# A change to a kernel

A Trainium2 kernel in raw Bass for eight cores. Each change is traced through the code before it is run; then its result is given, and at the end why.

## The inputs

The reference program's inputs, by name, type and shape, before any split over the cores:

~~~text
L0_attn_x: float32 [8, 2048, 1024]
L0_attn_ln_g: float32 [1024]
L0_attn_ln_b: float32 [1024]
L0_attn_Wx: float32 [1024, 1024]
L0_attn_Ww: float32 [1024, 1024]
L0_attn_bw: float32 [1024]
L0_attn_Wk: float32 [1024, 1024]
L0_attn_Wv: float32 [1024, 1024]
L0_attn_Wr: float32 [1024, 1024]
L0_attn_Wo: float32 [1024, 1024]
L0_ffn_ln_gamma: float32 [1024]
L0_ffn_ln_beta: float32 [1024]
L0_ffn_fc1_q: int32 [1024, 4096]
L0_ffn_fc1_scales: float32 [8, 4096]
L0_ffn_fc1_bias: float32 [4096]
L0_ffn_fc2_q: int32 [4096, 1024]
L0_ffn_fc2_scales: float32 [32, 1024]
L0_ffn_fc2_bias: float32 [1024]
~~~

## The kernel

This version passes the check below. Parts that the changes do not touch are left out, as marked.

~~~python
import itertools
import numpy as np
import ml_dtypes
from contextlib import ExitStack
import concourse.bass as bass
import concourse.mybir as mybir
from concourse.bass_utils import run_bass_kernel_spmd
F32 = mybir.dt.float32
F16 = mybir.dt.float16
BF16 = mybir.dt.bfloat16
I32 = mybir.dt.int32
AF = mybir.ActivationFunctionType
ALU = mybir.AluOpType
D = 1024
NH = 16
L = 128
W = 32
NSUB = 4
EPS = 1e-5
KSL = 8
T = 2048
NCH = T // L
K1_C = 64
R_C = 192
DEL_C = 320
EPS_C = 321
ES_C = 322
NE = 324
EST = 324
def build_constants():
    ind = np.triu(np.ones((L, L), np.float32))
    U = np.zeros((L, NE), np.float32)
# ... lines 33 to 43 left out
PRE = [("K", i) for i in range(8)] + [("Z", i) for i in range(2)] + [("R", i) for i in range(2)]
def slot_fill(s):
# ... lines 46 to 49 left out
    blks = [("V", 2 * s), ("V", 2 * s + 1)]
    if 0 < s and s + 1 < NCH:
        blks += [("Z", 2 * s + 2), ("Z", 2 * s + 3)]
    if s == 1:
        blks += [("R", 6), ("R", 7)]
    if 1 < s and p < NCH // 2:
        blks += [("K" if s % 2 == 0 else "R", 4 * p + j) for j in range(4)]
    return [blks[i:i + 1] for i in range(8)]
FILL = [slot_fill(s) for s in range(NCH)]
NF = 4
for _i in range(NF):
    FILL[NCH - 1][3 + _i] = [("F", _i)]
LEAD = [[("O", 2 * s - 2), ("O", 2 * s - 1)] if s else [("R", 2)] for s in range(NCH)]
ORDER = list(PRE)
for _s in range(NCH):
    ORDER += LEAD[_s]
    ORDER += [blk for pt in FILL[_s] for blk in pt]
ORDER += [("O", 2 * NCH - 2), ("O", 2 * NCH - 1)]
BLK_N = {blk: n for n, blk in enumerate(ORDER)}
NPB = 4
NW0 = 27
NDQ = 48
NQ2E = NDQ - 32
XT = [[s + 4] if s + 4 < NCH else [] for s in range(NCH)]
DQ_T = list(range(16, 48)) + list(range(16))
NST = 32
DQ_N = [0, 2, 2] + [3] * 8 + [2, 2, 6, 5, 5]
DQ = [list(range(sum(DQ_N[:s]), sum(DQ_N[:s + 1]))) for s in range(NCH)]
def build():
    nc = bass.Bass("TRN2", target_bir_lowering=False,
                   dynamic_dma_scratch_size=2048)
    ctx = ExitStack()
    def din(name, shape, dt=F32):
        return nc.dram_tensor(name, shape, dt, kind="ExternalInput").ap()
    x = din("x", [T, D])
    cols = din("cols", [128, 128])
    bw = din("bw", [D])
    WxT, Ww = din("WxT", [D, D]), din("Ww", [D, D])
    Wk, Wv, Wr, Wo = (din(n, [D, D]) for n in ("Wk", "Wv", "Wr", "Wo"))
    q1, s1 = din("q1", [D, 4096], I32), din("s1", [8, 4096])
    q2, s2, b2f = din("q2", [4096, D], I32), din("s2", [32, D]), din("b2f", [D])
    c_U = din("c_U", [L, NE], F16)
    c_MSK = din("c_MSK", [L, 128], BF16)
    out = nc.dram_tensor("out", [T, D], F32, kind="ExternalOutput").ap()
    def dram(name, shape, dt):
        return nc.dram_tensor(name, shape, dt, kind="Internal").ap()
    u_d = dram("u_d", [T, D], F32)
    xn2_d = dram("xn2_d", [T, D], BF16)
    w1_d = dram("w1_d", [128, 32 * D], BF16)
    w2_d = dram("w2_d", [128, 32 * D], BF16)
    s1b_d = dram("s1b_d", [8, 4096], BF16)
    s2b_d = dram("s2b_d", [32, D], BF16)
    ARENA = (nc.sbuf_bytes_remaining - 64) & ~31
    arena = nc.alloc_sbuf_tensor("arena", [128, ARENA], mybir.dt.uint8)
    abase = nc.lookup_mloc(arena).addr
    at = [abase]
    def sb(name, shape, dt):
        o = at[0]
        at[0] = (o + int(np.prod(shape[1:])) * mybir.dt.size(dt) + 31) & ~31
        assert at[0] <= abase + ARENA, (name, at[0] - abase)
        return nc.alloc_sbuf_tensor_at(name, shape, dt, offset=o)
    colt = sb("colt", [128, 128], F32)
# ... lines 112 to 130 left out
    sc2 = sb("sc2", [128, D], BF16)
# ... lines 132 to 145 left out
    at[0] = max(at[0], hbase + 28672)
# ... lines 147 to 159 left out
    S = [sb(f"S{i}", [128, 512], BF16) for i in range(2)]
# ... lines 161 to 167 left out
    dqi = [sb(f"dqi{i}", [128, D], I32) for i in range(3)]
    obase = at[0]
    sc1 = sb("sc1", [128, 4 * D], BF16)
    rbase = at[0]
    xr = [sb(f"xr{i}", [128, D], F32) for i in range(3)]
    xn2b = [sb(f"xn2b{i}", [128, D], BF16) for i in range(2)]
    NRA, NRB = 6, 6
    at[0] = ebase
    wsa = [sb(f"wsa{i}", [128, D], F32) for i in range(NRA)]
    assert at[0] <= eend
    at[0] = qbase
    wsb = [sb(f"wsb{i}", [128, D], F32) for i in range(3)]
    at[0] = rbase
    wsb += [sb(f"wsb{i + 3}", [128, D], F32) for i in range(3)]
    xq = [nc.alloc_sbuf_tensor_at(f"xq{i}", [128, D], F32, offset=nc.lookup_mloc(rfm[i]).addr)
          for i in range(2)]
    at[0] = wbase
    fw1 = sb("fw1", [128, 32 * D], BF16)
    assert at[0] == hbase
    fh = sb("fh", [128, 32 * 512], BF16)
    assert at[0] <= xbase
    at[0] = xbase
    fxn2 = [sb("fxn20", [128, KSL * 512], BF16)]
    assert at[0] == dbase
    fw2 = sb("fw2", [128, 32 * D], BF16)
    fu = [sb("fu0", [128, D], F32)]
    assert at[0] <= dend
    at[0] = qbase
    fxn2.append(sb("fxn21", [128, KSL * 512], BF16))
    b2h = sb("b2h", [128, D], F32)
    assert at[0] == obase
    fo = [sb(f"fo{i}", [128, D], F32) for i in range(2)]
    assert at[0] == rbase
    ft = [sb(f"ft{i}", [128, D], F32) for i in range(2)]
    fu += [sb(f"fu{i}", [128, D], F32) for i in range(1, 3)]
    at[0] = obase
    q2i = dqi + [sb(f"q2i{i}", [128, D], I32) for i in range(2)]
    NQ2 = 5
    up = nc.alloc_psum_tensor("up", [128, 1024], F32).ap()
    op = nc.alloc_psum_tensor("op", [128, 512], F32).ap()
    pb = [nc.alloc_psum_tensor(f"pb{i}", [128, 512], F32).ap() for i in range(NPB)]
    tb = nc.alloc_psum_tensor("tb", [128, 512], F32).ap()
    tbb = tb.bitcast(BF16)
    mbanks = [up[:, 0:512], up[:, 512:1024], op, tb] + pb
    f1b = [up[:, 0:512], up[:, 512:1024], op]
    def sem(name):
        return ctx.enter_context(nc.semaphore(name))
    d_c0, d_const, d_bw, d_scl = sem("d_c0"), sem("d_const"), sem("d_bw"), sem("d_scl")
    d_wa = [sem(f"d_wa{i}") for i in range(NRA)]
    d_wb = [sem(f"d_wb{i}") for i in range(NRB)]
    s_init, s_bw = sem("s_init"), sem("s_bw")
    s_ck, s_cw, s_cp = sem("s_ck"), sem("s_cw"), sem("s_cp")
    s_Mmm, s_Mev = sem("s_Mmm"), sem("s_Mev")
    d_x = [sem("d_x0"), sem("d_x1")]
    d_xq = [sem("d_xq0"), sem("d_xq1")]
    s_b1, s_v1, s_p1, s_xn, s_tx, s_xnf = (sem("s_b1"), sem("s_v1"), sem("s_p1"),
                                           sem("s_xn"), sem("s_tx"), sem("s_xnf"))
    s_mm = {kd: sem(f"s_mm{kd}") for kd in "ZKRVO"}
    s_za, s_ze, s_zl, s_sp = sem("s_za"), sem("s_ze"), sem("s_zl"), sem("s_sp")
    s_re, s_rl, s_r, s_k, s_v = sem("s_re"), sem("s_rl"), sem("s_r"), sem("s_k"), sem("s_v")
    s_Emm, s_E, s_kt, s_rt, s_r0 = (sem("s_Emm"), sem("s_E"), sem("s_kt"), sem("s_rt"),
                                    sem("s_r0"))
    s_P, s_pe, s_PV, s_y = sem("s_P"), sem("s_pe"), sem("s_PV"), sem("s_y")
    s_sa, s_Sa, s_Sd, s_S = sem("s_sa"), sem("s_Sa"), sem("s_Sd"), sem("s_S")
    d_xt, d_kh = sem("d_xt"), sem("d_kh")
    d_xr = [sem(f"d_xr{i}") for i in range(3)]
    d_u = [sem(f"d_u{i}") for i in range(3)]
    d_n = [sem("d_n0"), sem("d_n1")]
    s_b2, s_v2, s_p2, s_u, s_b3, s_v3, s_p3 = (sem("s_b2"), sem("s_v2"), sem("s_p2"), sem("s_u"),
                                               sem("s_b3"), sem("s_v3"), sem("s_p3"))
    s_x2 = sem("s_x2")
    d_dqi = [sem(f"d_dqi{i}") for i in range(3)]
    d_sc = sem("d_sc")
    d_q2 = [sem(f"d_q2{i}") for i in range(NQ2)]
    d_dqw = [sem("d_dqw0"), sem("d_dqw1")]
    s_dq = sem("s_dq")
    d_w1 = [sem(f"d_w1{i}") for i in range(4)]
    d_w2 = [sem(f"d_w2{i}") for i in range(4)]
    d_b2 = sem("d_b2")
    d_fx = [sem(f"d_fx{i}") for i in range(2)]
    d_mi = [sem(f"d_mi{j}") for j in range(3)]
    d_o = [sem("d_o0"), sem("d_o1")]
    s_b2h, s_fx, s_f1, s_silu, s_f2 = (sem("s_b2h"), sem("s_fx"), sem("s_f1"),
                                       sem("s_silu"), sem("s_f2"))
    s_xp, s_t, s_bn, s_mv, s_rs = sem("s_xp"), sem("s_t"), sem("s_bn"), sem("s_mv"), sem("s_rs")
    s_id, s_out = sem("s_id"), sem("s_out")
    s_free = {"Z": s_sp, "K": s_k, "R": s_re, "V": s_v, "O": s_u, "F": s_silu}
    s_mm["F"] = s_f1
    def tx_bank(c):
        return op.bitcast(BF16) if c in (1, 3) else tbb
    def x_home(c):
        if c in (2, 3):
            return xq[c - 2], 1, d_xq[c - 2]
        return xb[c % 2], (c // 2 if c >= 4 else 1), d_x[c % 2]
    def sync_prog(e):
        def x_load(c):
            dst, _, done = x_home(c)
            if c >= 4:
                e.wait_ge(s_xn, 1 + (c - 4) if c < 6 else c - 1)
            e.dma_start(out=dst[:, :], in_=x[L * c:L * (c + 1), :]).then_inc(done, 16)
        def wk_load(n):
            if n >= NRA:
                e.wait_ge(s_ck, n - NRA + 1)
            e.dma_start(out=wsa[n % NRA][:, :],
                        in_=Wk[128 * n:128 * (n + 1), :]).then_inc(d_wa[n % NRA], 16)
        def ww_load(n):
            h, j = n // 4, n % 4
            r = 8 + n
            if r - NRA < 8:
                e.wait_ge(s_ck, r - NRA + 1)
            else:
                e.wait_ge(s_cw, r - NRA - 7)
            e.dma_start(out=wsa[r % NRA][:, :].rearrange("q (a f) -> q a f", a=2),
                        in_=Ww[256 * j:256 * (j + 1), 512 * h:512 * (h + 1)].rearrange(
                            "(a q) f -> q a f", q=128)).then_inc(d_wa[r % NRA], 16)
        def wb_load(n):
            if n >= NRB:
                e.wait_ge(s_cp, n - NRB + 1)
            src = (WxT, Wr, Wv, Wo)[n // 8]
            e.dma_start(out=wsb[n % NRB][:, :],
                        in_=src[128 * (n % 8):128 * (n % 8 + 1), :]).then_inc(d_wb[n % NRB], 16)
# ... lines 289 to 291 left out
        for n in range(3):
            wk_load(n)
        x_load(2)
        wk_load(3)
        x_load(3)
        for n in range(4, 8):
            wk_load(n)
# ... lines 299 to 305 left out
        for n in range(4, 8):
            ww_load(n)
        for dst, src in ((cU, c_U), (msk, c_MSK)):
            e.dma_start(out=dst[:, :], in_=src).then_inc(d_const, 16)
        for n in range(8, 16):
            wb_load(n)
        x_load(4)
        for n in range(16, 24):
            wb_load(n)
        x_load(5)
        for n in range(24, 32):
            wb_load(n)
        k_transpose(e, 0)
        e.wait_ge(s_cp, 28)
        xr_load(e, 0)
        e.wait_ge(d_scl, 32)
        e.dma_start(out=sc1[:, :], in_=s1b_d.unsqueeze(1).broadcast_to(
            [8, 16, 4096])).then_inc(d_sc, 16)
        e.dma_start(out=sc2[:, :], in_=s2b_d.unsqueeze(1).broadcast_to(
            [32, 4, D])).then_inc(d_sc, 16)
        for s in range(NCH):
            for c in XT[s]:
                if s:
                    xn_transpose(e, c)
            if s == 0:
                e.wait_ge(s_cp, 32)
                for t in range(3):
                    dq_load(e, t)
            else:
                xr_load(e, s)
            if s + 6 < NCH:
                x_load(s + 6)
            if s == 14:
                e.wait_ge(s_mm["R"], 32)
                e.wait_ge(s_mm["V"], 28)
                e.wait_ge(d_n[0], 16 * 2)
                e.wait_ge(d_n[1], 16 * 2)
                fx_load(e, 0)
            if 0 < s < NCH - 1:
                k_transpose(e, s)
            for t in DQ[s][:1]:
                dq_store(e, t)
            if s >= 2:
                attn_stores(e, s - 2)
            for t in DQ[s][1:]:
                dq_store(e, t)
            if s == 15:
                e.wait_ge(s_mm["Z"], 32)
                w1_load(e, 2)
        sync_ffn(e)
    def xr_load(e, s):
        if s >= 3:
            e.wait_ge(d_u[s % 3], 16 * (s // 3))
        e.dma_start(out=xr[s % 3][:, :],
                    in_=x[L * s:L * (s + 1), :]).then_inc(d_xr[s % 3], 16)
    def xn_transpose(e, c):
        p, t0 = c // 2, 128 * (c % 2)
        e.wait_ge(s_xn, c + 1)
        if p >= 3:
            e.wait_ge(s_mm["V"], 4 * (p - 2))
        e.dma_start_transpose(out=xn_fm[p % 3][:, :, t0:t0 + 128],
                              in_=xn_tm[:, :]).then_inc(d_xt, 16)
    def k_transpose(e, c):
        e.wait_ge(s_kt, 4 * (c + 1))
        if c:
            e.wait_ge(s_sa, c)
        e.dma_start_transpose(out=khtm[:, :].rearrange("q (k f) -> q k f", k=KSL),
                              in_=kt3[:, :, :].rearrange("q k t -> q (k t)")).then_inc(d_kh, 16)
    def attn_stores(e, c):
        e.wait_ge(s_u, 2 * (c + 1))
        e.dma_start(out=u_d[L * c:L * (c + 1), :], in_=xr[c % 3][:, :]).then_inc(d_u[c % 3], 16)
        e.wait_ge(s_x2, c + 1)
        e.dma_start(out=xn2_d[L * c:L * (c + 1), :],
                    in_=xn2b[c % 2][:, :]).then_inc(d_n[c % 2], 16)
    def dq_load(e, n):
        t = DQ_T[n]
        if t < 32:
            blk, j = t // 8, t % 8
            src = q1[128 * j:128 * (j + 1), 1024 * blk:1024 * (blk + 1)]
        else:
            src = q2[128 * (t - 32):128 * (t - 31), :]
        e.dma_start(out=dqi[n % 3][:, :], in_=src).then_inc(d_dqi[n % 3], 16)
    def dq_store(e, n):
        t = DQ_T[n]
        e.wait_ge(s_dq, n + 1)
        if n < NST:
            dst = w1_d if t < 32 else w2_d
            e.dma_start(out=dst[:, D * (t % 32):D * (t % 32 + 1)],
                        in_=dqw[n % 2][:, :]).then_inc(d_dqw[n % 2], 16)
        if n + 3 < NDQ:
            dq_load(e, n + 3)
    def fx_load(e, g):
        e.dma_start_transpose(out=fxn2[g % 2][:, :].rearrange("q (k t) -> q k t", k=KSL),
                              in_=xn2_d[512 * g:512 * (g + 1), :]).then_inc(d_fx[g % 2], 16)
    def w1_load(e, b):
        for t in range(2):
            e.wait_ge(d_dqw[t], 16 * 4 * (b - 1))
        e.dma_start(out=fw1[:, 8192 * b:8192 * (b + 1)],
                    in_=w1_d[:, 8192 * b:8192 * (b + 1)]).then_inc(d_w1[b], 16)
    def q2_load(e, m):
        e.dma_start(out=q2i[m % NQ2][:, :],
                    in_=q2[128 * (NQ2E + m):128 * (NQ2E + m + 1), :]).then_inc(d_q2[m % NQ2], 16)
    def u_load(e, c):
        e.dma_start(out=fu[c % 3][:, :],
                    in_=u_d[L * c:L * (c + 1), :]).then_inc(d_mi[c % 3], 16)
    def sync_ffn(e):
        e.wait_ge(s_mm["V"], 32)
        w1_load(e, 3)
        attn_stores(e, NCH - 2)
        for m in range(NQ2):
            q2_load(e, m)
        e.wait_ge(s_sp, 32)
        e.wait_ge(s_r, 32)
        e.wait_ge(d_xt, 16 * (NCH - 5))
        e.wait_ge(s_kt, 4 * NCH)
        e.wait_ge(s_rt, 2 * NCH)
        for t in range(2):
            e.wait_ge(d_dqw[t], 16 * NST // 2)
        for b in range(4):
            e.dma_start(out=fw2[:, 4096 * b:4096 * (b + 1)],
                        in_=w2_d[:, 4096 * b:4096 * (b + 1)]).then_inc(d_w2[b], 16)
        for m in range(NQ2, 8):
            e.wait_ge(s_dq, NDQ + m - NQ2 + 1)
            q2_load(e, m)
        attn_stores(e, NCH - 1)
        for m in range(8, 32 - NQ2E):
            e.wait_ge(s_dq, NDQ + m - NQ2 + 1)
            q2_load(e, m)
        for b in range(3):
            e.wait_ge(d_u[b], 16 * (6 if b == 0 else 5))
        for b in range(2):
            e.wait_ge(d_n[b], 16 * 8)
        for c in range(3):
            u_load(e, c)
        e.wait_ge(s_dq, NDQ + 32 - NQ2E)
        e.dma_start(out=b2h[:, :], in_=b2f[None, :].broadcast_to([128, D])).then_inc(d_b2, 16)
        fx_load(e, 1)
        for g in range(4):
            if g in (1, 2):
                e.wait_ge(s_f1, 32 * g)
                fx_load(e, g + 1)
            for c in range(4 * g, 4 * g + 4):
                if c == NCH - 1:
                    break
                e.wait_ge(s_out, c + 1)
                e.dma_start(out=out[L * c:L * (c + 1), :],
                            in_=fo[c % 2][:, :]).then_inc(d_o[c % 2], 16)
                if c + 3 < NCH:
                    u_load(e, c + 3)
        for h in range(2):
            e.wait_ge(s_out, NCH + h)
            e.dma_start(out=out[L * (NCH - 1):L * NCH, 512 * h:512 * (h + 1)],
                        in_=fo[1][:, 512 * h:512 * (h + 1)]).then_inc(d_o[1], 16)
        e.wait_ge(d_o[0], 16 * 8)
        e.wait_ge(d_o[1], 16 * 9)
    def tensor_prog(e):
# ... lines 462 to 465 left out
        for k in range(KSL):
            e.wait_ge(s_ck, k + 1)
            for m in range(4):
                for q in range(2):
                    f0 = D * k + 128 * (2 * m + q)
                    ins = e.matmul(pb[m][:, 256 * q:256 * (q + 1)], wK[:, f0:f0 + 128],
                                   xn_fm[0][:, k, :], start=(k == 0 and q == 0),
                                   stop=(k == KSL - 1), skip_group_check=True)
                if k == KSL - 1:
                    ins.then_inc(s_mm["K"], 1)
            if k == 2:
                tensor_xT(e, 2)
# ... lines 478 to 494 left out
        for h in range(2):
            kb = (6, 4)[h]
            for k in range(KSL):
                if h == 0:
                    e.wait_ge(s_cp, k + 1)
                e.wait_ge(s_cw, 4 * h + k // 2 + 1)
                if k < kb:
# ... lines 502 to 512 left out
    def tensor_xT(e, c):
        e.wait_ge(s_xn, c + 1)
        if c == 4:
            e.wait_ge(s_Mev, 16)
        if c >= 2:
            e.wait_ge(s_xnf, c - 1)
        for k in range(KSL):
            ins = e.transpose(tx_bank(c)[:, 128 * k:128 * (k + 1)], xn_tm[:, 128 * k:128 * (k + 1)],
                              idn[:, :])
        ins.then_inc(s_tx, 1)
    def tensor_block(e, blk):
        kd, idx = blk
# ... lines 525 to 532 left out
        if kd == "O":
            c, h = idx // 2, idx % 2
            e.wait_ge(s_y, 2 * c + 2)
            if idx == 0:
                e.wait_ge(s_cp, 32)
            for k in range(KSL):
                ins = e.matmul(bank, yfm[c % 2][:, 128 * k:128 * (k + 1)],
                               wO[:, D * k + 512 * h:D * k + 512 * (h + 1)], start=(k == 0),
                               stop=(k == KSL - 1), skip_group_check=True)
        elif kd in "ZV":
# ... lines 543 to 547 left out
            if kd == "V" and idx == 0:
                e.wait_ge(s_cp, 24)
            xs = xn_fm[(c // 2) % 3]
            t0 = 128 * (c % 2)
# ... lines 552 to 558 left out
        else:
# ... lines 560 to 562 left out
            if kd == "R" and idx == 0:
                e.wait_ge(s_cp, 16)
            for q in range(2):
                f0 = 128 * (2 * m + q)
                for k in range(KSL):
                    ins = e.matmul(bank[:, 256 * q:256 * (q + 1)], w[:, D * k + f0:D * k + f0 + 128],
                                   xn_fm[p % 3][:, k, :], start=(k == 0), stop=(k == KSL - 1),
                                   skip_group_check=True)
        ins.then_inc(s_mm[kd], 1)
    def tensor_E(e, c, sl):
        if c == 0 and sl == 0:
            e.wait_ge(d_const, 32)
        if sl < 2:
            if c:
                e.wait_ge(s_pe, 2 * c)
        else:
            e.wait_ge(s_E, 8 * c + sl - 1)
        e.wait_ge(s_sp, 2 * c + 1 + sl // 4)
        e.matmul(up[:, 512 * (sl % 2):512 * (sl % 2) + NE], spb[c % 2][:, 128 * sl:128 * (sl + 1)],
                 cU[:, :], start=True, stop=True, skip_group_check=True).then_inc(s_Emm, 1)
# ... lines 583 to 600 left out
    def tensor_PV(e, c, hh):
# ... lines 602 to 615 left out
        for q in range(4):
            sl = 4 * hh + q
            for u in range(2):
                h = 2 * sl + u
                ins = e.matmul(op[64 * u:64 * u + 64, 128 * q:128 * (q + 1)],
                               vtm[c % 2][:, 64 * h:64 * (h + 1)],
                               pev[hh][:, 512 * u + 128 * q:512 * u + 128 * (q + 1)],
                               start=False, stop=(q == 3), skip_group_check=True)
        ins.then_inc(s_PV, 1)
    def tensor_sadd(e, c):
        e.wait_ge(d_kh, 16 * (c + 1))
        if c:
            e.wait_ge(s_S, c)
        else:
            e.wait_ge(s_xnf, 5)
        for h in range(NH):
            ins = e.matmul(tb[64 * (h % 2):64 * (h % 2) + 64, 64 * (h // 2):64 * (h // 2) + 64],
                           khtm[:, 64 * h:64 * (h + 1)], vtm[c % 2][:, 64 * h:64 * (h + 1)],
                           start=True, stop=True, skip_group_check=True)
        ins.then_inc(s_sa, 1)
    def tensor_slot(e, s):
        def fill(i):
            for blk in FILL[s][i]:
                tensor_block(e, blk)
# ... lines 640 to 665 left out
    def tensor_f1(e, g, n, bank):
        fx = fxn2[g % 2]
        if g == 0 and n % 8 == 0:
            if n < 16:
                e.wait_ge(s_dq, NST + n + 8)
            else:
                e.wait_ge(d_w1[n // 8], 16)
        for k in range(KSL):
            if n == 0:
                e.wait_ge(s_fx, KSL * g + k + 1)
            c0 = 8192 * (n // 8) + 1024 * k + 128 * (n % 8)
            ins = e.matmul(bank, fw1[:, c0:c0 + 128],
                           fx[:, 512 * k:512 * (k + 1)], start=(k == 0),
                           stop=(k == KSL - 1), skip_group_check=True)
        ins.then_inc(s_f1, 1)
    def tensor_ffn(e):
        e.wait_ge(s_pe, 2 * NCH)
        for g in range(4):
            for n in range(NF if g == 0 else 0, 32):
                N = 32 * g + n
                if N == NF + 2:
                    tensor_block(e, ("O", 2 * NCH - 2))
                    tensor_block(e, ("O", 2 * NCH - 1))
                    e.wait_ge(s_y, 2 * NCH)
                if N >= NF + 3:
                    e.wait_ge(s_silu, N - 2)
                tensor_f1(e, g, n, f1b[(N - NF) % 3])
            if g == 0:
                e.wait_ge(s_v, 2 * NCH)
                e.wait_ge(s_u, 2 * NCH)
            for j in range(4):
                for hf in range(2):
                    i = 2 * (4 * g + j) + hf
                    if i >= 4:
                        e.wait_ge(s_t, i - 3)
                    for k in range(32):
                        if j == 0 and hf == 0:
                            e.wait_ge(s_silu, 32 * g + k + 1)
                        if i == 0 and k < NQ2E and k % 4 == 0:
                            e.wait_ge(d_w2[k // 4], 16)
                        if i == 0 and k >= NQ2E:
                            e.wait_ge(s_dq, NDQ + k - NQ2E + 1)
                        ins = e.matmul(pb[i % 4], fh[:, 512 * k + 128 * j:512 * k + 128 * (j + 1)],
                                       fw2[:, D * k + 512 * hf:D * k + 512 * (hf + 1)],
                                       start=(k == 0), stop=(k == 31), skip_group_check=True)
                    ins.then_inc(s_f2, 1)
    def vector_prog(e):
        e.memset(ones, 1.0).then_inc(s_init, 1)
        e.memset(nhalf[:, :], -0.5).then_inc(s_init, 1)
        e.memset(S[0][:, :], 0.0).then_inc(s_init, 1)
        vector_ln1(e, 0)
        vector_ln1(e, 1)
        vector_xnf(e, 0)
        vector_xnf(e, 1)
        vector_ln1(e, 2)
        vector_ln1(e, 3)
        vector_xnf(e, 2)
        vector_xnf(e, 3)
        for n in range(8):
            h, j = n // 4, n % 4
            r = 8 + n
            e.wait_ge(d_wa[r % NRA], 16 * (r // NRA + 1))
            e.tensor_copy(out=wV[:, 2 * D * j:2 * D * (j + 1)].rearrange("q (a f) -> q a f", a=2)
                          [:, :, 512 * h:512 * (h + 1)],
                          in_=wsa[r % NRA][:, :].rearrange("q (a f) -> q a f", a=2)).then_inc(s_cw, 1)
        e.wait_ge(d_bw, 32)
        for h in range(2):
            e.tensor_copy(out=bwrow[0:1, 512 * h:512 * (h + 1)],
                          in_=zs[h][0:1, :]).then_inc(s_bw, 1)
        vector_ln1(e, 4)
        for blk in PRE:
            vector_block(e, blk)
        for s in range(NCH):
            vector_slot(e, s)
        vector_ln2(e, NCH - 1)
        vector_u(e, NCH - 1)
        for m in range(4):
            vector_dequant2(e, m)
        for m in range(4, 32 - NQ2E):
            vector_dequant2(e, m)
        vector_ffn(e)
    def vector_ln1(e, c):
        m = mv1[c % 2]
        xt, n, landed = x_home(c)
        e.wait_ge(landed, 16 * n)
        for h in range(2):
            e.bn_stats(out=bn1[:, 6 * h:6 * h + 6],
                       in_=xt[:, 512 * h:512 * (h + 1)]).then_inc(s_b1, 1)
        e.wait_ge(s_b1, 3 * c + 2)
        if c >= 2:
            e.wait_ge(s_p1, 2 * (c - 1))
        e.bn_aggr(out=m[:, 0:2], in_=bn1[:, :]).then_inc(s_b1, 1)
        e.wait_ge(s_b1, 3 * c + 3)
        e.tensor_scalar(out=m[:, 2:3], in0=m[:, 1:2], scalar1=(1.0 + EPS), scalar2=EPS * EPS,
                        op0=ALU.mult, op1=ALU.add).then_inc(s_v1, 1)
    def vector_xnf(e, c):
        p = c // 2
        t0 = 128 * (c % 2)
        if c < 5:
            e.wait_ge(s_tx, c + 1)
        else:
            e.wait_ge(d_xt, 16 * (c - 4))
        if c == 0:
            e.wait_ge(d_c0, 16)
        for k in range(KSL):
            xf = xn_fm[p % 3][:, k, t0:t0 + 128]
            ins = e.tensor_scalar(out=xf,
                                  in0=tx_bank(c)[:, 128 * k:128 * (k + 1)] if c < 5 else xf, scalar1=gcol[:, k:k + 1],
                                  scalar2=bcol[:, k:k + 1], op0=ALU.mult, op1=ALU.add)
        ins.then_inc(s_xnf, 1)
    def vector_block(e, blk):
        kd, idx = blk
        bank = pb[BLK_N[blk] % NPB]
        c, h = idx // 2, idx % 2
        if kd == "Z":
            e.wait_ge(s_zl, idx + 1)
            if c >= 2:
                e.wait_ge(s_Emm, 8 * (c - 1))
            e.scalar_tensor_tensor(out=spb[c % 2][:, 512 * h:512 * (h + 1)], in0=bank, scalar=0.0,
                                   in1=zs[idx % 2][:, :], op0=ALU.max,
                                   op1=ALU.add).then_inc(s_sp, 1)
    def vector_kt(e, c, hh):
        p, t0 = c // 2, 128 * (c % 2)
        a, b = 4 * hh, 4 * hh + 4
        Ec = Eb[c % 2]
        e.wait_ge(s_E, 8 * c + b)
        e.wait_ge(s_k, 4 * p + 2 * (hh + 1))
        e.wait_ge(s_r, 4 * p + 2 * (hh + 1))
        if c:
            e.wait_ge(s_P, 2 * c - 1 + hh)
            if hh == 0:
                e.wait_ge(d_kh, 16 * c)
                e.wait_ge(s_r0, 2 * c)
        for h, kh in enumerate((ktil, kt3)):
            n = 64 * (h + 1)
            e.tensor_mul(out=kh[:, a:b, :], in0=kfm[p % 2][:, a:b, t0:t0 + n],
                         in1=Ec[:, a:b, K1_C * h:K1_C * h + n]).then_inc(s_kt, 1)
        e.tensor_mul(out=rtil[:, a:b, :], in0=rfm[p % 2][:, a:b, t0:t0 + 128],
                     in1=Ec[:, a:b, R_C:R_C + 128]).then_inc(s_rt, 1)
    def vector_pe(e, c, hh):
        if c == 0 and hh == 0:
            e.wait_ge(d_const, 32)
        e.wait_ge(s_P, 2 * c + hh + 1)
        if c:
            e.wait_ge(s_PV, 2 * c - 1 + hh)
        e.tensor_tensor(out=pev[hh][:, :].rearrange("q (n t) -> q n t", t=128),
                        in0=up.rearrange("q (n t) -> q n t", t=128),
                        in1=msk[:, :].unsqueeze(1).broadcast_to([128, 8, 128]),
                        op=ALU.mult).then_inc(s_pe, 1)
    def vector_state(e, c):
        e.wait_ge(s_sa, c + 1)
        e.tensor_tensor(out=Sa[:, :].rearrange("q (s n) -> q s n", n=64),
                        in0=tb.rearrange("q (s n) -> q s n", n=64),
                        in1=Eb[c % 2][:, :, EPS_C:EPS_C + 1].broadcast_to([128, KSL, 64]),
                        op=ALU.mult).then_inc(s_Sa, 1)
        e.wait_ge(s_Sa, c + 1)
        e.wait_ge(s_Sd, c + 1)
        if c:
            e.wait_ge(s_PV, 2 * c)
        e.tensor_add(out=S[(c + 1) % 2][:, :], in0=Sd[:, :], in1=Sa[:, :]).then_inc(s_S, 1)
    def vector_ln2(e, c):
        m = mv2[c % 2]
        for h in range(2):
            e.wait_ge(s_mm["O"], 2 * c + h + 1)
            e.bn_stats(out=bn2[:, 6 * h:6 * h + 6],
                       in_=pb[BLK_N[("O", 2 * c + h)] % NPB]).then_inc(s_b2, 1)
        e.wait_ge(s_b2, 3 * c + 2)
        if c >= 2:
            e.wait_ge(s_p2, 2 * (c - 1))
        e.bn_aggr(out=m[:, 0:2], in_=bn2[:, :]).then_inc(s_b2, 1)
        e.wait_ge(s_b2, 3 * c + 3)
        e.tensor_scalar_add(out=m[:, 2:3], in0=m[:, 1:2], scalar1=EPS).then_inc(s_v2, 1)
    def vector_u(e, c):
        xu = xr[c % 3]
        e.wait_ge(s_p2, 2 * c + 1)
        e.wait_ge(d_xr[c % 3], 16 * (c // 3 + 1))
        for h in range(2):
            e.scalar_tensor_tensor(out=xu[:, 512 * h:512 * (h + 1)],
                                   in0=pb[BLK_N[("O", 2 * c + h)] % NPB], scalar=rs2[c % 2][:, 0:1],
                                   in1=xu[:, 512 * h:512 * (h + 1)], op0=ALU.mult,
                                   op1=ALU.add).then_inc(s_u, 1)
            e.wait_ge(s_u, 2 * c + h + 1)
            e.bn_stats(out=bn3[:, 6 * h:6 * h + 6],
                       in_=xu[:, 512 * h:512 * (h + 1)]).then_inc(s_b3, 1)
        m = mv3[c % 2]
        e.wait_ge(s_b3, 3 * c + 2)
        if c >= 2:
            e.wait_ge(s_p3, 3 * (c - 1))
        e.bn_aggr(out=m[:, 0:2], in_=bn3[:, :]).then_inc(s_b3, 1)
        e.wait_ge(s_b3, 3 * c + 3)
        e.tensor_scalar_add(out=m[:, 2:3], in0=m[:, 1:2], scalar1=EPS).then_inc(s_v3, 1)
        e.tensor_scalar(out=m[:, 3:4], in0=m[:, 1:2], scalar1=(1.0 + EPS), scalar2=EPS * EPS,
                        op0=ALU.mult, op1=ALU.add).then_inc(s_v3, 1)
    def vector_dequant(e, n):
        b, t = n % 2, DQ_T[n]
        if n == 0:
            e.wait_ge(d_sc, 32)
        e.wait_ge(d_dqi[n % 3], 16 * (n // 3 + 1))
        if n >= NST:
            if t % 8 == 0:
                kd = "KR"[t // 8]
                e.wait_ge(s_mm[kd], 32)
            dst = fw1[:, D * t:D * (t + 1)]
        else:
            if n >= 2:
                e.wait_ge(d_dqw[b], 16 * (n // 2))
            dst = dqw[b][:, :]
        scl = sc1[:, D * (t // 8):D * (t // 8 + 1)] if t < 32 else sc2[:, :]
        e.scalar_tensor_tensor(out=dst, in0=dqi[n % 3][:, :], scalar=-128.0, op0=ALU.add,
                               in1=scl, op1=ALU.mult).then_inc(s_dq, 1)
    def vector_dequant2(e, m):
        k = NQ2E + m
        e.wait_ge(d_q2[m % NQ2], 16 * (m // NQ2 + 1))
        if m == 0:
            e.wait_ge(s_mm["O"], 2 * NCH)
            for b in range(2):
                e.wait_ge(d_dqw[b], 16 * NST // 2)
        e.scalar_tensor_tensor(out=fw2[:, D * k:D * (k + 1)], in0=q2i[m % NQ2][:, :],
                               scalar=-128.0, op0=ALU.add, in1=sc2[:, :],
                               op1=ALU.mult).then_inc(s_dq, 1)
    def vector_slot(e, s):
        dq = iter(DQ[s])
        def fill(i):
            for blk in FILL[s][i]:
                vector_block(e, blk)
        def dequant(n=1):
            for t in itertools.islice(dq, n):
                vector_dequant(e, t)
        if 0 < s and s + 4 < NCH:
            vector_ln1(e, s + 4)
        if s:
            vector_ln2(e, s - 1)
        vector_kt(e, s, 0)
        if s:
            vector_u(e, s - 1)
        vector_kt(e, s, 1)
        dequant()
        fill(2)
        vector_pe(e, s, 0)
        for c in XT[s]:
            vector_xnf(e, c)
        if s:
            fill(3)
        fill(4)
        vector_pe(e, s, 1)
        fill(5)
        if s == NCH - 2:
            vector_fx(e, 0)
        dequant(1)
        dequant(5)
        if s + 1 < NCH:
            vector_state(e, s)
    def vector_fx(e, g):
        e.wait_ge(d_fx[g % 2], 16 * (g // 2 + 1))
        for k in range(KSL):
            sl = fxn2[g % 2][:, 512 * k:512 * (k + 1)]
            e.tensor_scalar(out=sl, in0=sl, scalar1=g2col[:, k:k + 1], scalar2=b2col[:, k:k + 1],
                            op0=ALU.mult, op1=ALU.add).then_inc(s_fx, 1)
    def vector_ffn(e):
        e.wait_ge(d_b2, 16)
        e.tensor_scalar_mul(out=b2h[:, :], in0=b2h[:, :], scalar1=0.5).then_inc(s_b2h, 1)
        for c in range(NCH):
            b, q = c % 2, c % 3
            e.wait_ge(s_xp, 2 * (c + 1))
            for hf in range(2):
                i = 2 * c + hf
                tl = ft[b][:, 512 * hf:512 * (hf + 1)]
                e.wait_ge(s_f2, i + 1)
                e.scalar_tensor_tensor(out=tl, in0=pb[i % 4], scalar=0.5, op0=ALU.mult,
                                       in1=tl, op1=ALU.add).then_inc(s_t, 1)
                e.wait_ge(s_t, i + 1)
                if c >= 2 and hf == 0:
                    e.wait_ge(s_mv, c - 1)
                e.bn_stats(out=bnst[:, 12 * b + 6 * hf:12 * b + 6 * hf + 6],
                           in_=tl).then_inc(s_bn, 1)
            e.wait_ge(s_bn, 2 * (c + 1))
            if c >= 2:
                e.wait_ge(s_rs, 4 * (c - 1))
            e.bn_aggr(out=mv[:, 2 * b:2 * b + 2],
                      in_=bnst[:, 12 * b:12 * (b + 1)]).then_inc(s_mv, 1)
            if c % 4 == 0 and c // 4 + 1 < 4:
                vector_fx(e, c // 4 + 1)
            e.wait_ge(d_mi[q], 16 * (c // 3 + 1))
            for h in range(1 if c < NCH - 1 else 2):
                fs = slice(0, D) if c < NCH - 1 else slice(512 * h, 512 * (h + 1))
                e.wait_ge(s_id, c + 1 + h)
                e.tensor_add(out=fo[b][:, fs], in0=fo[b][:, fs], in1=fu[q][:, fs]).then_inc(s_out, 1)
# ... lines 953 to 971 left out
    def scalar_block(e, blk):
        kd, idx = blk
        bank = pb[BLK_N[blk] % NPB]
        if kd == "F":
            if idx == 0:
                e.wait_ge(d_c0, 16)
                e.wait_ge(s_S, NCH - 1)
                e.wait_ge(s_PV, 2 * NCH - 2)
            e.wait_ge(s_f1, idx + 1)
            e.activation(out=fh[:, 512 * idx:512 * (idx + 1)], in_=bank, func=AF.Silu,
                         bias=b1col[:, idx:idx + 1]).then_inc(s_silu, 1)
        if kd == "Z":
            z = zs[idx % 2]
            e.wait_ge(s_mm["Z"], idx + 1)
            if idx >= 2:
                e.wait_ge(s_sp, idx - 1)
# ... lines 988 to 992 left out
        elif kd == "K":
            p, m = idx // 4, idx % 4
            e.wait_ge(s_mm["K"], idx + 1)
            if p >= 2:
                e.wait_ge(s_kt, 4 * 2 * (p - 1))
            e.activation(out=kfm[p % 2][:, 2 * m:2 * m + 2, :].rearrange("q s t -> q (s t)"),
                         in_=bank, func=AF.Identity).then_inc(s_k, 1)
        elif kd == "V":
            c, h = idx // 2, idx % 2
            e.wait_ge(s_mm["V"], idx + 1)
            if c >= 2:
                e.wait_ge(s_sa, c - 1)
            e.activation(out=vtm[c % 2][:, 512 * h:512 * (h + 1)], in_=bank,
                         func=AF.Identity).then_inc(s_v, 1)
        elif kd == "R":
            p, m = idx // 4, idx % 4
            e.wait_ge(s_mm["R"], idx + 1)
            if idx:
                e.wait_ge(s_r, idx)
# ... lines 1012 to 1019 left out
    def scalar_E(e, c, sl):
        e.wait_ge(s_Emm, 8 * c + sl + 1)
        if c >= 2 and sl == 0:
            e.wait_ge(s_S, c - 1)
            e.wait_ge(s_kt, 4 * (c - 1))
            e.wait_ge(s_rt, 2 * (c - 1))
            e.wait_ge(s_r0, 2 * (c - 1))
        e.activation(out=Eb[c % 2][:, sl, 0:NE],
                     in_=up[:, 512 * (sl % 2):512 * (sl % 2) + NE], func=AF.Exp).then_inc(s_E, 1)
    def scalar_y(e, c, hh):
        e.wait_ge(s_PV, 2 * c + hh + 1)
        if c >= 2:
            e.wait_ge(s_mm["O"], 2 * (c - 1))
        e.activation(out=yfm[c % 2][:, 512 * hh:512 * (hh + 1)], in_=op,
                     func=AF.Identity).then_inc(s_y, 1)
    def scalar_x2(e, c):
        e.wait_ge(s_p3, 3 * (c + 1))
        e.wait_ge(s_u, 2 * (c + 1))
        if c >= 2:
            e.wait_ge(d_n[c % 2], 16 * (c // 2))
        e.activation(out=xn2b[c % 2][:, :].rearrange("q (j k r) -> q k j r", j=8, k=8),
                     in_=xr[c % 3][:, :].rearrange("q (k j r) -> q k j r", j=8, k=8),
                     func=AF.Identity, scale=m3c[:, 4 * c + 1:4 * c + 2], bias=nm3[c % 2][:, 0:1]).then_inc(s_x2, 1)
    def scalar_slot(e, s):
        def fill(i):
            for blk in FILL[s][i]:
                scalar_block(e, blk)
# ... lines 1047 to 1071 left out
    def scalar_ffn(e):
        for g in range(4):
            for n in range(NF if g == 0 else 0, 32):
# ... lines 1075 to 1077 left out
                if n == NF and g == 0:
                    e.wait_ge(s_PV, 2 * NCH)
                    e.wait_ge(s_r0, 2 * NCH)
                if n == NF + 7 and g == 0:
# ... lines 1082 to 1090 left out
    def scalar_out(e, c):
        b = c % 2
        e.wait_ge(s_rs, 4 * (c + 1))
        if c >= 2:
            e.wait_ge(d_o[b], 16 * (c // 2))
        for h in range(1 if c < NCH - 1 else 2):
            fs = slice(0, D) if c < NCH - 1 else slice(512 * h, 512 * (h + 1))
            e.activation(out=fo[b][:, fs], in_=ft[b][:, fs], func=AF.Identity,
                         scale=rs[:, 4 * b + 1:4 * b + 2],
                         bias=rs[:, 4 * b + 3:4 * b + 4]).then_inc(s_id, 1)
    def gpsimd_prog(e):
# ... lines 1102 to 1106 left out
        for n in range(32):
# ... lines 1108 to 1113 left out
            e.tensor_copy(out=dst[:, D * k:D * (k + 1)],
                          in_=wsb[n % NRB][:, :]).then_inc(s_cp, 1)
            if n == NW0:
                gpsimd_r0(e, 0, 0)
                gpsimd_r0(e, 0, 1)
        for s in range(NCH):
# ... lines 1120 to 1128 left out
            if s + 1 < NCH:
# ... lines 1130 to 1132 left out
                e.tensor_tensor(out=Sd[:, :].rearrange("q (s n) -> q s n", n=64),
                                in0=S[s % 2][:, :].rearrange("q (s n) -> q s n", n=64),
                                in1=Eb[s % 2][:, :, DEL_C:DEL_C + 1].broadcast_to([128, KSL, 64]),
                                op=ALU.mult).then_inc(s_Sd, 1)
        gpsimd_ln2(e, NCH - 1)
        gpsimd_ln3(e, NCH - 1)
        gpsimd_ffn(e)
    def gpsimd_xn(e, c):
# ... lines 1141 to 1145 left out
        e.tensor_scalar(out=r[:, 1:2], in0=m[:, 0:1], scalar1=r[:, 0:1], scalar2=-1.0,
                        op0=ALU.mult, op1=ALU.mult).then_inc(s_p1, 1)
        e.wait_ge(s_p1, 2 * c + 2)
        if 0 < c < 6:
# ... lines 1150 to 1152 left out
        e.tensor_scalar(out=xn_tm[:, :], in0=x_home(c)[0][:, :], scalar1=r[:, 0:1],
                        scalar2=r[:, 1:2], op0=ALU.mult, op1=ALU.add).then_inc(s_xn, 1)
    def gpsimd_r0(e, c, hh):
        a, b = 4 * hh, 4 * hh + 4
        e.wait_ge(s_rt, 2 * c + hh + 1)
        if c:
            e.wait_ge(s_PV, 2 * c - 1 + hh)
        e.tensor_tensor(out=rt0[:, a:b, :].rearrange("q s (i t) -> q s i t", t=64),
                        in0=rtil[:, a:b, :].rearrange("q s (i t) -> q s i t", t=64),
                        in1=Eb[c % 2][:, a:b, ES_C:ES_C + 2].unsqueeze(3).broadcast_to(
                            [128, 4, 2, 64]), op=ALU.mult).then_inc(s_r0, 1)
    def gpsimd_ln2(e, c):
        m = mv2[c % 2]
        e.wait_ge(s_v2, c + 1)
        if c >= 2:
            e.wait_ge(s_u, 2 * (c - 1))
        e.tensor_tensor(out=rs2[c % 2][:, :], in0=m[:, 2:3], in1=nhalf[:, 0:1],
                        op=ALU.pow).then_inc(s_p2, 1)
        e.wait_ge(s_p2, 2 * c + 1)
        e.tensor_scalar(out=m3c[:, 4 * c + 3:4 * c + 4], in0=m[:, 0:1], scalar1=rs2[c % 2][:, 0:1],
                        scalar2=-1.0, op0=ALU.mult, op1=ALU.mult).then_inc(s_p2, 1)
    def gpsimd_ln3(e, c):
        m = mv3[c % 2]
# ... lines 1176 to 1179 left out
        e.tensor_scalar(out=m3c[:, 4 * c + 2:4 * c + 3], in0=m[:, 0:1],
                        scalar1=m3c[:, 4 * c:4 * c + 1], scalar2=-1.0, op0=ALU.mult,
                        op1=ALU.mult).then_inc(s_p3, 1)
        if c >= 2:
            e.wait_ge(s_x2, c - 1)
        e.tensor_scalar(out=nm3[c % 2][:, 0:1], in0=m[:, 0:1],
                        scalar1=m3c[:, 4 * c + 1:4 * c + 2], scalar2=-1.0, op0=ALU.mult,
                        op1=ALU.mult).then_inc(s_p3, 1)
    def gpsimd_ffn(e):
        e.wait_ge(s_b2h, 1)
        gpsimd_pre(e, 0)
        for c in range(NCH):
# ... lines 1192 to 1203 left out
            e.tensor_scalar(out=rs[:, 4 * b + 2:4 * b + 3], in0=mv[:, 2 * b:2 * b + 1],
                            scalar1=rs[:, 4 * b + 1:4 * b + 2], scalar2=-1.0,
                            op0=ALU.mult, op1=ALU.mult).then_inc(s_rs, 1)
            e.wait_ge(s_rs, 4 * c + 3)
            e.tensor_add(out=rs[:, 4 * b + 3:4 * b + 4], in0=rs[:, 4 * b + 2:4 * b + 3],
                         in1=m3c[:, 4 * c + 3:4 * c + 4]).then_inc(s_rs, 1)
    def gpsimd_pre(e, c):
        b, q = c % 2, c % 3
        e.wait_ge(d_mi[q], 16 * (c // 3 + 1))
        if c >= 2:
            e.wait_ge(s_id, c - 1)
        e.tensor_scalar(out=ft[b][:, :], in0=fu[q][:, :],
                        scalar1=m3c[:, 4 * c:4 * c + 1], scalar2=m3c[:, 4 * c + 2:4 * c + 3],
                        op0=ALU.mult, op1=ALU.add).then_inc(s_xp, 1)
        e.wait_ge(s_xp, 2 * c + 1)
        e.tensor_add(out=ft[b][:, :], in0=ft[b][:, :], in1=b2h[:, :]).then_inc(s_xp, 1)
# ... lines 1220 to 1226 left out
def by_group(v):
    v = np.reshape(v, (8, 8, 16)).transpose(1, 0, 2)
    return np.ascontiguousarray(np.reshape(v, (KSL, 128)).T)
def hidden(a):
    lead = np.shape(a)[:-1]
    a = np.reshape(a, lead + (32, 32, 4))
    return np.ascontiguousarray(np.swapaxes(a, -3, -2)).reshape(lead + (4096,))
# ... lines 1234 to 1252 left out
        q2=np.ascontiguousarray(np.reshape(L0_ffn_fc2_q, (32, 32, 4, D)).transpose(
            1, 0, 2, 3)).reshape(4096, D),
# ... lines 1255 to 1262 left out
~~~

## The check

Each version is built for the chip and then run in the instruction-level simulator with its race detector on. The run must end, and the outputs must be finite and agree with the reference within bounds. A version can fail by a data race, a semaphore race, a deadlock, NaN or inf, wrong values, a read of memory that it has not written, or a refusal by the build. The simulator fills memory that was never written with NaN and refuses most reads of bytes that still belong to an earlier tile.

## Change 1, to the kernel above

~~~diff
--- before.py
+++ after.py
@@ -68,12 +68,10 @@
 BLK_N = {blk: n for n, blk in enumerate(ORDER)}
 NPB = 4
 NW0 = 27
-NDQ = 48
-NQ2E = NDQ - 32
+DQ_T = list(range(16, 62)) + list(range(16)) + [62, 63]
+NST, NDQ = 46, 64
 XT = [[s + 4] if s + 4 < NCH else [] for s in range(NCH)]
-DQ_T = list(range(16, 48)) + list(range(16))
-NST = 32
-DQ_N = [0, 2, 2] + [3] * 8 + [2, 2, 6, 5, 5]
+DQ_N = [0, 2] + [4] * 11 + [6, 4, 6]
 DQ = [list(range(sum(DQ_N[:s]), sum(DQ_N[:s + 1]))) for s in range(NCH)]
 def build():
     nc = bass.Bass("TRN2", target_bir_lowering=False,
@@ -200,9 +198,6 @@
     assert at[0] == rbase
     ft = [sb(f"ft{i}", [128, D], F32) for i in range(2)]
     fu += [sb(f"fu{i}", [128, D], F32) for i in range(1, 3)]
-    at[0] = obase
-    q2i = dqi + [sb(f"q2i{i}", [128, D], I32) for i in range(2)]
-    NQ2 = 5
     up = nc.alloc_psum_tensor("up", [128, 1024], F32).ap()
     op = nc.alloc_psum_tensor("op", [128, 512], F32).ap()
     pb = [nc.alloc_psum_tensor(f"pb{i}", [128, 512], F32).ap() for i in range(NPB)]
@@ -238,11 +233,10 @@
     s_x2 = sem("s_x2")
     d_dqi = [sem(f"d_dqi{i}") for i in range(3)]
     d_sc = sem("d_sc")
-    d_q2 = [sem(f"d_q2{i}") for i in range(NQ2)]
     d_dqw = [sem("d_dqw0"), sem("d_dqw1")]
     s_dq = sem("s_dq")
     d_w1 = [sem(f"d_w1{i}") for i in range(4)]
-    d_w2 = [sem(f"d_w2{i}") for i in range(4)]
+    d_w2 = [sem(f"d_w2{i}") for i in range(6)]
     d_b2 = sem("d_b2")
     d_fx = [sem(f"d_fx{i}") for i in range(2)]
     d_mi = [sem(f"d_mi{j}") for j in range(3)]
@@ -323,16 +317,16 @@
             [8, 16, 4096])).then_inc(d_sc, 16)
         e.dma_start(out=sc2[:, :], in_=s2b_d.unsqueeze(1).broadcast_to(
             [32, 4, D])).then_inc(d_sc, 16)
-        for s in range(NCH):
+        e.wait_ge(s_cp, 32)
+        dq_load(e, 0)
+        for s in range(1, NCH):
             for c in XT[s]:
-                if s:
-                    xn_transpose(e, c)
-            if s == 0:
-                e.wait_ge(s_cp, 32)
-                for t in range(3):
-                    dq_load(e, t)
-            else:
-                xr_load(e, s)
+                xn_transpose(e, c)
+            xr_load(e, s)
+            if s == 1:
+                dq_load(e, 1)
+                dq_load(e, 2)
+                x_load(6)
             if s + 6 < NCH:
                 x_load(s + 6)
             if s == 14:
@@ -341,7 +335,7 @@
                 e.wait_ge(d_n[0], 16 * 2)
                 e.wait_ge(d_n[1], 16 * 2)
                 fx_load(e, 0)
-            if 0 < s < NCH - 1:
+            if s < NCH - 1:
                 k_transpose(e, s)
             for t in DQ[s][:1]:
                 dq_store(e, t)
@@ -402,9 +396,6 @@
             e.wait_ge(d_dqw[t], 16 * 4 * (b - 1))
         e.dma_start(out=fw1[:, 8192 * b:8192 * (b + 1)],
                     in_=w1_d[:, 8192 * b:8192 * (b + 1)]).then_inc(d_w1[b], 16)
-    def q2_load(e, m):
-        e.dma_start(out=q2i[m % NQ2][:, :],
-                    in_=q2[128 * (NQ2E + m):128 * (NQ2E + m + 1), :]).then_inc(d_q2[m % NQ2], 16)
     def u_load(e, c):
         e.dma_start(out=fu[c % 3][:, :],
                     in_=u_d[L * c:L * (c + 1), :]).then_inc(d_mi[c % 3], 16)
@@ -412,8 +403,6 @@
         e.wait_ge(s_mm["V"], 32)
         w1_load(e, 3)
         attn_stores(e, NCH - 2)
-        for m in range(NQ2):
-            q2_load(e, m)
         e.wait_ge(s_sp, 32)
         e.wait_ge(s_r, 32)
         e.wait_ge(d_xt, 16 * (NCH - 5))
@@ -421,23 +410,20 @@
         e.wait_ge(s_rt, 2 * NCH)
         for t in range(2):
             e.wait_ge(d_dqw[t], 16 * NST // 2)
-        for b in range(4):
-            e.dma_start(out=fw2[:, 4096 * b:4096 * (b + 1)],
-                        in_=w2_d[:, 4096 * b:4096 * (b + 1)]).then_inc(d_w2[b], 16)
-        for m in range(NQ2, 8):
-            e.wait_ge(s_dq, NDQ + m - NQ2 + 1)
-            q2_load(e, m)
-        attn_stores(e, NCH - 1)
-        for m in range(8, 32 - NQ2E):
-            e.wait_ge(s_dq, NDQ + m - NQ2 + 1)
-            q2_load(e, m)
+        for b in range(6):
+            if b == 3:
+                attn_stores(e, NCH - 1)
+                e.wait_ge(s_PV, 2 * NCH)
+                e.wait_ge(s_mm["O"], 2 * NCH)
+            e.dma_start(out=fw2[:, 5120 * b:5120 * (b + 1)],
+                        in_=w2_d[:, 5120 * b:5120 * (b + 1)]).then_inc(d_w2[b], 16)
         for b in range(3):
             e.wait_ge(d_u[b], 16 * (6 if b == 0 else 5))
         for b in range(2):
             e.wait_ge(d_n[b], 16 * 8)
         for c in range(3):
             u_load(e, c)
-        e.wait_ge(s_dq, NDQ + 32 - NQ2E)
+        e.wait_ge(s_dq, NDQ)
         e.dma_start(out=b2h[:, :], in_=b2f[None, :].broadcast_to([128, D])).then_inc(d_b2, 16)
         fx_load(e, 1)
         for g in range(4):
@@ -701,10 +687,10 @@
                     for k in range(32):
                         if j == 0 and hf == 0:
                             e.wait_ge(s_silu, 32 * g + k + 1)
-                        if i == 0 and k < NQ2E and k % 4 == 0:
-                            e.wait_ge(d_w2[k // 4], 16)
-                        if i == 0 and k >= NQ2E:
-                            e.wait_ge(s_dq, NDQ + k - NQ2E + 1)
+                        if i == 0 and k < 30 and k % 5 == 0:
+                            e.wait_ge(d_w2[k // 5], 16)
+                        if i == 0 and k >= 30:
+                            e.wait_ge(s_dq, NDQ + k - 31)
                         ins = e.matmul(pb[i % 4], fh[:, 512 * k + 128 * j:512 * k + 128 * (j + 1)],
                                        fw2[:, D * k + 512 * hf:D * k + 512 * (hf + 1)],
                                        start=(k == 0), stop=(k == 31), skip_group_check=True)
@@ -739,10 +725,8 @@
             vector_slot(e, s)
         vector_ln2(e, NCH - 1)
         vector_u(e, NCH - 1)
-        for m in range(4):
-            vector_dequant2(e, m)
-        for m in range(4, 32 - NQ2E):
-            vector_dequant2(e, m)
+        for n in range(NDQ - 2, NDQ):
+            vector_dequant(e, n)
         vector_ffn(e)
     def vector_ln1(e, c):
         m = mv1[c % 2]
@@ -861,28 +845,21 @@
         if n == 0:
             e.wait_ge(d_sc, 32)
         e.wait_ge(d_dqi[n % 3], 16 * (n // 3 + 1))
-        if n >= NST:
-            if t % 8 == 0:
-                kd = "KR"[t // 8]
-                e.wait_ge(s_mm[kd], 32)
-            dst = fw1[:, D * t:D * (t + 1)]
-        else:
+        if n < NST:
             if n >= 2:
                 e.wait_ge(d_dqw[b], 16 * (n // 2))
             dst = dqw[b][:, :]
+        elif t < 32:
+            if t % 8 == 0:
+                e.wait_ge(s_mm["KR"[t // 8]], 32)
+            dst = fw1[:, D * t:D * (t + 1)]
+        else:
+            if t == 62:
+                e.wait_ge(s_mm["O"], 2 * NCH)
+            dst = fw2[:, D * (t - 32):D * (t - 31)]
         scl = sc1[:, D * (t // 8):D * (t // 8 + 1)] if t < 32 else sc2[:, :]
         e.scalar_tensor_tensor(out=dst, in0=dqi[n % 3][:, :], scalar=-128.0, op0=ALU.add,
                                in1=scl, op1=ALU.mult).then_inc(s_dq, 1)
-    def vector_dequant2(e, m):
-        k = NQ2E + m
-        e.wait_ge(d_q2[m % NQ2], 16 * (m // NQ2 + 1))
-        if m == 0:
-            e.wait_ge(s_mm["O"], 2 * NCH)
-            for b in range(2):
-                e.wait_ge(d_dqw[b], 16 * NST // 2)
-        e.scalar_tensor_tensor(out=fw2[:, D * k:D * (k + 1)], in0=q2i[m % NQ2][:, :],
-                               scalar=-128.0, op0=ALU.add, in1=sc2[:, :],
-                               op1=ALU.mult).then_inc(s_dq, 1)
     def vector_slot(e, s):
         dq = iter(DQ[s])
         def fill(i):
@@ -899,7 +876,8 @@
         if s:
             vector_u(e, s - 1)
         vector_kt(e, s, 1)
-        dequant()
+        if s > 1:
+            dequant()
         fill(2)
         vector_pe(e, s, 0)
         for c in XT[s]:
@@ -911,8 +889,7 @@
         fill(5)
         if s == NCH - 2:
             vector_fx(e, 0)
-        dequant(1)
-        dequant(5)
+        dequant(6)
         if s + 1 < NCH:
             vector_state(e, s)
     def vector_fx(e, g):
~~~

### Trace

1. The hunks in diff order.
   - Constants: `DQ_T`, `NST, NDQ = 46, 64` and `DQ_N` are new; `NQ2E` goes.
   - Buffers and semaphores: `q2i`, `NQ2` and `d_q2` go; `d_w2` grows from 4 to 6.
   - `sync_prog`: `dq_load(0)` moves before the loop, and `dq_load(1)`, `dq_load(2)` and `x_load(6)` move to s == 1. The loop starts at 1.
   - `sync_ffn`: the `q2_load` calls go. fw2 comes in six loads of 5120 columns, with `s_PV` and `s_mm["O"]` waits before b = 3. The later wait becomes `s_dq >= NDQ`.
   - `tensor_ffn`: new f2 waits on `d_w2[k // 5]` and `s_dq`.
   - Vector: `vector_dequant2` goes, `vector_dequant` gains an fw2 branch, a tail covers n = 62 and 63, and the slot calls become `if s > 1: dequant()` and `dequant(6)`.

2. Tile indices. `DQ_N` has 2 + 11 + 3 = 16 entries and sums to 0+2+44+16 = 62. Slot 1 takes n = 0,1; slots 2 to 12 take 2..45; slot 13 takes 46..51; slot 14 takes 52..55; slot 15 takes 56..61. The tail takes 62 and 63. `DQ_T` maps n 0..15 to t 16..31, n 16..45 to t 32..61, n 46..61 to t 0..15, and the last two to t 62 and 63. Every tile 0..63 occurs once. The consumers agree: slot 1 takes two through `dequant(6)`, and a six-tile slot takes one and then five.

3. Loads and stores at the start. Sync waits `s_cp` 32 before `dq_load(0)`, so the staging tiles that alias dqi are consumed. At s = 1, `xn_transpose(5)` needs `s_xn` 6, which follows `vector_ln1(e, 5)` at the head of vector slot 1, ahead of any dequant. Could the late loads 1 and 2 block the vector queue in a cycle? Its first use is after `vector_pe(1, 1)`, and sync issues them with no intervening wait on a later vector action. `x_load(6)` waits `s_xn` 5 and serves `vector_ln1(e, 6)` in slot 2, so the move leaves it in time.

4. Middle trip, slot 2, n = 2..5. n = 2 needs dqi[2] at 16 and `d_dqw[0]` at 16, from store 0. n = 3 and n = 4 use loads made by stores 0 and 1; n = 4 also needs store 2. n = 5 needs load 5, made by `dq_store(2)`, and `d_dqw[1]` at 32, from `dq_store(3)`. That store sits after `attn_stores(0)`, so the vector queue now depends inside slot 2 on `s_u` 2 and `s_x2` 1. `vector_u(0)` ran in slot 1. The place of `scalar_x2` inside `scalar_slot` is left out. The passing code gives comparable evidence: its slot 13 held n = 32..37, and n = 36 needed the load made by `dq_store(33)`, also after `attn_stores(11)`, at the same point of the slot. The relation s to s−2 is the same, so no printed cycle arises.

5. Reuse of dqi and dqw. `dq_load(n+3)` follows `s_dq >= n+1`, so dqi[n%3] has been read. Store n+2 follows dequant n+2, which waits for store n, so each `d_dqw` semaphore has one store in flight. Each `d_dqi` semaphore is serialised in the same way. No intermediate count can be met by another DMA.

6. Direct fw1 tiles. n = 46 has t = 0 and waits `s_mm["K"]` 32; it is the first dequant of slot 13, as n = 32 was. n = 54 has t = 8, waits for R at 32, and is third in slot 14, as before. `tensor_f1` waits `NST + n + 8`: 54 for n = 0, which covers n 46..53, and 62 for n = 8, which covers up to 61. Tiles 16..31 are n 0..15, so `16 * 4 * (b - 1)` gives four or eight stores per buffer. The counts hold.

7. Last trips. Slot 15: store 56 loads 59, then `attn_stores(13)`, then 57 loads 60, 58 loads 61, 59 loads 62 and 60 loads 63. Store 61 loads nothing since 64 is not below NDQ. For t = 62 the source is `q2[128*30:128*31]`, within 4096 rows. The tail therefore has both inputs without any store for 62 or 63. `s_mm["O"]` 32 was already awaited by `vector_ln2(15)`.

8. fw2 from DRAM. Before the loads, `16 * NST // 2` = 368 = 16·23, and each of the two buffers has 23 stores. Six loads of five tiles cover tiles 0..29, and w2_d holds exactly t 32..61 there. Tiles 0..14 keep the old waits. Tiles 15..29 follow `attn_stores(15)`, hence `s_u` 32, plus PV 32 and O 32. The vector queue formerly wrote tiles 16 up after O 32; sync's `s_u` 32 carries that engine's earlier work. f2 waits at k = 0, 5, ..., 25 on `d_w2`, then 63 at k = 30 and 64 at k = 31. Those match n = 62 and 63.

9. A dropped wait. The removed code waited `d_dqw[b], 16 * NST // 2` before writing fw2 on the vector queue; the new t = 62 branch has only O. Can stores 44 and 45 still be reading dqw under tiles 30 and 31? The vector queue last waits `d_dqw` at 16·22, and nothing it waits on from there to the tail's writes carries sync's 368 wait. If dqw lay under those tiles, no `d_dqw` wait at 368 would stand before the write. The allocation of dqw is in left-out lines, so overlap is not shown. The old wait covered all of tiles 16..31 at once, so it does not place dqw there. For tiles 0..29, including any dqw under them, sync waits 368. This stays the open risk.

10. Aliases at the end. fxn21 and b2h take 8192 + 4096 bytes ending at obase, which is the three dqi tiles. Sync waits `s_dq` 64 before the b2h load and `fx_load(1)`, so dqi is finished with. `u_load` precedes that wait, as before; fu1 and fu2 lie over xr[2] and xn2b, guarded by the `d_u` and `d_n` waits. fu0 follows fw2 and comes after PV, O and the dqw wait. sc1 shares bytes with fo, written only after `s_rs`, which the vector FFN produces after its tail.

11. Deadlock at the tail. Sync's O 32 comes from the O blocks run at N == NF + 2, before `tensor_f1` needs `s_dq` 62 or the late fw1 loads. `w1_load(3)` precedes the new waits. `s_x2` 16 is produced in partly left-out scalar code, but old f2 also depended on `attn_stores(15)` before the later q2 loads. No new edge closes a loop.

12. Legality. The new vector operands are the same int32, BF16 and SBUF forms as before. The semaphore total falls by three, and no SBUF allocation is added. The Trainium skill's DMA page says that the full increment means landed data; every printed new load is awaited at its full count.

13. Weighing. Indices, counts, stores and loads all agree. The riskiest new access is the vector write to fw2 tiles 30 and 31; for readers of the old contents the line `e.wait_ge(s_mm["O"], 2 * NCH)` closes it, except for a dqw placement that is not printed. The forecast is a pass, with a data race as the leading alternative.

Verdict before the run: it passes the check (chance of passing: 79 in 100).

### Result

The version passed the check.

## Why change 1 passed

A near version read memory that it had not written, or went out of bounds:

~~~text
RuntimeError: Attempt to read data for sbuf tensor fw1_130 (id: 94) accessed memory that's potentially conflicting with
  - wK_68 (line 110, 
~~~

From that version to this one (the hunks that bear on the fault; 11 others are left out):

~~~diff
--- before.py
+++ after.py
@@ -69,10 +69,8 @@
 NPB = 4
 NW0 = 27
-NDQ = 48
-NQ2E = NDQ - 32
+DQ_T = list(range(16, 62)) + list(range(16)) + [62, 63]
+NST, NDQ = 46, 64
 XT = [[s + 4] if s + 4 < NCH else [] for s in range(NCH)]
-DQ_T = list(range(16, 48)) + list(range(16))
-NST = 32
-DQ_N = [0, 2, 2] + [3] * 8 + [2, 2, 8, 3, 5]
+DQ_N = [0, 2] + [4] * 11 + [6, 4, 6]
 DQ = [list(range(sum(DQ_N[:s]), sum(DQ_N[:s + 1]))) for s in range(NCH)]
 def build():
@@ -900,5 +877,6 @@
             vector_u(e, s - 1)
         vector_kt(e, s, 1)
-        dequant()
+        if s > 1:
+            dequant()
         fill(2)
         vector_pe(e, s, 0)
@@ -912,6 +890,5 @@
         if s == NCH - 2:
             vector_fx(e, 0)
-        dequant(1)
-        dequant(5)
+        dequant(6)
         if s + 1 < NCH:
             vector_state(e, s)
~~~

The easiest break is a slot's quota against what its calls can take. In `vector_slot`, `dq = iter(DQ[s])` is local, so tiles left in it are never dequantised. Here the calls are `dequant()` for s > 1 and `dequant(6)`: six tiles in slot 1, seven later. `DQ_N = [0, 2] + [4] * 11 + [6, 4, 6]` never exceeds that, and n = 62 and 63 go in the tail, so all 64 are written.

The near version had `[2, 2, 8, 3, 5]` with `dequant()`, `dequant(1)`, `dequant(5)`: three calls that take seven of the eight tiles 32..39 of slot 13. n = 39, t = 7, is lost. n = 40 then raises `s_dq` to 40, so `NST + n + 8` = 40 lets `tensor_f1` read fw1 tile 7 unwritten. The message names fw1 against wK; that the pair is tile 7 over wK's last 1024 columns is likely, since the placement of wK is left out. Later its `s_dq` would stop at 47: by the first kernel's code `dq_store(47)` waits for 48, and every `q2_load` that `vector_dequant2` needs comes after it on the sync queue (not run). The rule, that most reads of bytes that still belong to an earlier tile are refused, comes from the check; the quota from the code. The first kernel was safe with at most six tiles against seven.

On a chip. No chip run of this version is shown, and a pass in the simulator leaves that open.

The trace in hindsight. Step 2 decided it: every tile occurs once, and "a six-tile slot takes one and then five" keeps the quota within the calls. Step 13 ranked another access as riskiest, so the near version's fault was closed without being singled out.

Step 10 is false in "`s_rs`, which the vector FFN produces": the printed increments of `s_rs` are in `gpsimd_ffn`.

Step 9 rested on the left-out place of dqw; no detector report came, so that doubt is settled for the simulator only. Step 4 leaned on the left-out `scalar_slot`, and step 11 on partly left-out scalar code; the run ended without a deadlock.

To carry over. When a per-slot work list is re-quotaed, compare each slot's count with the total its consuming calls can take, since a semaphore count can still be reached by a later tile while a skipped one stays unwritten.
